# A change to a kernel

A Trainium2 kernel in Tile for eight cores. Each change is traced through the code before it is run; then its result is given, and at the end why.

## The inputs

From the reference program:

~~~python
kernel_name = 'mk_xattn_ffn_d2_seqx_r8_916309'
~~~

The reference program's inputs, by name, type and shape, before any split over the cores:

~~~text
x: bfloat16 [32, 64, 128]
ctx_1024: bfloat16 [32, 64, 128]
L0_xattn_Wq: bfloat16 [128, 128]
L0_xattn_bq: bfloat16 [128]
L0_xattn_Wk: bfloat16 [128, 128]
L0_xattn_bk: bfloat16 [128]
L0_xattn_Wv: bfloat16 [128, 128]
L0_xattn_bv: bfloat16 [128]
L0_xattn_Wo: bfloat16 [128, 128]
L0_xattn_bo: bfloat16 [128]
L0_ffn_w_gate: bfloat16 [128, 8]
L0_ffn_w_g: bfloat16 [8, 128, 176]
L0_ffn_w_u: bfloat16 [8, 128, 176]
L0_ffn_w_d: bfloat16 [8, 176, 128]
L1_xattn_Wq: bfloat16 [128, 128]
L1_xattn_bq: bfloat16 [128]
L1_xattn_Wk: bfloat16 [128, 128]
L1_xattn_bk: bfloat16 [128]
L1_xattn_Wv: bfloat16 [128, 128]
L1_xattn_bv: bfloat16 [128]
L1_xattn_Wo: bfloat16 [128, 128]
L1_xattn_bo: bfloat16 [128]
L1_ffn_gate_w: bfloat16 [128, 8]
L1_ffn_W1: bfloat16 [8, 128, 512]
L1_ffn_b1: bfloat16 [8, 512]
L1_ffn_W2: bfloat16 [8, 512, 128]
L1_ffn_b2: bfloat16 [8, 128]
~~~

## The kernel

This version passes the check below.

~~~python
import contextlib
import functools
import numpy as np
import concourse.bass as bass
from concourse import mybir
from concourse.kernels.custom_comms.operand import DstId, remote_transfer
from concourse.libnrt import (
    TRN2_NUM_CORES_PER_NODE,
    PhysicalAddress,
    get_dma_mask_from_physical,
    logical_to_physical_core_id,
)
ACT = mybir.ActivationFunctionType
ALU = mybir.AluOpType
AX = mybir.AxisListType
BF = mybir.dt.bfloat16
F16 = mybir.dt.float16
F32 = mybir.dt.float32
U32 = mybir.dt.uint32
EPS = 1e-5
FILL = {}
NODE = TRN2_NUM_CORES_PER_NODE
@functools.cache
def _routes(node):
    phys = [logical_to_physical_core_id(lg, node, trn_type="TRN2") for lg in range(NODE)]
    to0 = [get_dma_mask_from_physical(p, phys[lg - lg % 8]) for lg, p in enumerate(phys)]
    return {p: (lg % 8, phys[lg - lg % 8], to0[lg], sum(m.bit_count() for m in to0[lg - lg % 8:lg - lg % 8 + 8]))
            for lg, p in enumerate(phys)}
def input_shard_spec():
    eight = ("core_a", "core_b", "hbm")
    return {"x": (eight, None, None), "ctx_1024": (eight, None, None)}
def _consts():
    p = np.arange(128)
    mv = np.zeros((128, 2, 32), np.float16)
    for i in range(2):
        for c in range(32):
            mv[:, i, c] = (c // 8) == 2 * i + p // 64
    m8 = np.zeros((128, 8), np.float16)
    for j in range(8):
        m8[:, j] = (p // 8) % 8 == j
    return np.ascontiguousarray(np.concatenate([mv.reshape(128, 64), m8], axis=1))
def kernel(tc, ins, outs):
    nc = tc.nc
    mask_d = nc.inline_tensor(_consts(), name="masks")
    out = outs[0]
    pid = nc.sync.partition_id()
    NC0, NC1 = 11, 32
    RS8 = float(1.0 / np.sqrt(8.0))
    with contextlib.ExitStack() as es:
        cp = es.enter_context(tc.sbuf_pool(name="cp", bufs=1))
        cur = [0]
        class PerStream:
            def __init__(self, name, bufs):
                self.pools = [es.enter_context(tc.sbuf_pool(name=f"{name}{t}", bufs=bufs)) for t in range(2)]
            def tile(self, shape, dt, name):
                return self.pools[cur[0]].tile(shape, dt, name=f"{name}q{cur[0]}", tag=name)
        wk = PerStream("wk", 4)
        hp_ = PerStream("hp", 3)
        hq_ = PerStream("hq", 8)
        pres = es.enter_context(tc.psum_pool(name="pres", bufs=1))
        pools = [es.enter_context(tc.psum_pool(name=f"pst{t}", bufs=3)) for t in range(2)]
        npe = [0]
        fills, banks = {}, {}
        def fill(out):
            name = out.tensor.name
            bank, fresh = banks[name]
            banks[name] = (bank, False)
            fills[npe[0]] = [
                nc.tensor.matmul(bank, lhsT=wz[:, 0:128], rhs=wz[:, 0:bank.shape[1]], start=fresh, stop=True,
                                 skip_group_check=True).ins for _ in range(FILL.get(npe[0], 0))]
            npe[0] += 1
        def mm(out, **kw):
            fill(out)
            return nc.tensor.matmul(out, **kw)
        def tr(out, in_, ident_):
            fill(out)
            return nc.tensor.transpose(out, in_, ident_)
        def big(t, shape, dt, name):
            raw = pools[t].tile([128, 512], F32, name=f"{name}s{t}", tag=f"big{t}")
            banks[raw[:].tensor.name] = (raw[:, 0:256], True)
            n = int(np.prod(shape[1:]))
            v = raw[:, 0:n] if dt == F32 else raw[:].bitcast(dt)[:, 0:n]
            return v if len(shape) == 2 else v.rearrange("p (a b) -> p a b", a=shape[1])
        wz = cp.tile([128, 256], BF, name="wz")
        nc.vector.memset(wz[:], 0.0)
        epst = cp.tile([128, 1], F32, name="epst")
        nc.vector.memset(epst[:], EPS)
        x_sb = cp.tile([128, 2, 128], BF, name="x_sb")
        ctx_sb = cp.tile([128, 2, 128], BF, name="ctx_sb")
        c16 = cp.tile([128, 128], F16, name="c16t")
        msk = cp.tile([128, 72], F16, name="msk")
        wn = [cp.tile([128, 4, 128], BF, name=f"wn{l}") for l in range(2)]
        bro = [cp.tile([128, 4, 128], BF, name=f"bro{l}") for l in range(2)]
        for l in range(2):
            nc.vector.memset(bro[l][:], 0.0)
        ones = cp.tile([128, 256], BF, name="ones")
        nc.vector.memset(ones[:], 1.0)
        wgate = [cp.tile([128, 8], BF, name=f"wgate{l}") for l in range(2)]
        gbc = cp.tile([128, 8], BF, name="gbc")
        wg = cp.tile([128, 8, 176], BF, name="wg")
        wu = cp.tile([128, 8, 176], BF, name="wu")
        wd = cp.tile([128, NC0, 128], BF, name="wd")
        w1 = cp.tile([128, 8, 512], BF, name="w1")
        w1b = cp.tile([128, 8, 512], BF, name="w1b")
        w1e = cp.tile([128, 8, 512], BF, name="w1e")
        w2 = cp.tile([128, NC1, 128], BF, name="w2")
        b2s = cp.tile([128, 128], BF, name="b2s")
        nc.vector.memset(c16[:], 0.0)
        nc.gpsimd.affine_select(out=c16[:], in_=c16[:], pattern=[[-1, 128]], compare_op=ALU.not_equal, fill=1.0, base=0,
                                channel_multiplier=1)
        nc.gpsimd.memset(b2s[:], 0.0)
        evs = [cp.tile([64, 8, 256], BF, name=f"every{t}") for t in range(2)]
        mhalf = cp.tile([128, 1], F32, name="mhalf")
        nc.gpsimd.memset(mhalf[:], -0.5)
        tokview = lambda a: a.rearrange("b s d -> (b s) d").rearrange("(t p) d -> p t d", p=128)
        ld = nc.sync.dma_start
        def ld_w(l, i, n, q=ld):
            return q(out=wn[l][:, i, :], in_=ins[f"L{l}_xattn_{n}"][:, :])
        def ld_b(l, i, n, q=ld):
            return q(out=bro[l][0:1, i, :], in_=ins[f"L{l}_xattn_{n}"].rearrange("(o d) -> o d", o=1))
        xv = ins["x"].rearrange("b s d -> (b s) d").rearrange("(t p o) d -> o p t d", p=64, o=2)
        for o in range(2):
            ld(out=x_sb[64 * o:64 * o + 64, :, :], in_=xv[o])
        ld(out=ctx_sb[:], in_=tokview(ins["ctx_1024"]))
        first = []
        nc.gpsimd.dma_start(out=msk[:], in_=mask_d[:, :])
        ld_w(0, 0, "Wk")
        ld_w(0, 1, "Wq")
        ld_b(0, 0, "bk")
        ld_b(0, 1, "bq")
        ld_w(0, 2, "Wv")
        ld_b(0, 2, "bv")
        ld_w(0, 3, "Wo")
        ld_b(0, 3, "bo")
        ld(out=wgate[0][:], in_=ins["L0_ffn_w_gate"][:, :])
        ld(out=wg[:], in_=ins["L0_ffn_w_g"].rearrange("e d m -> d e m"))
        for i, n in enumerate(("Wk", "Wq", "Wv", "Wo")):
            ld_w(1, i, n)
        ld(out=wu[:], in_=ins["L0_ffn_w_u"].rearrange("e d m -> d e m"))
        for i, n in enumerate(("bk", "bq", "bv", "bo")):
            ld_b(1, i, n)
        ld(out=wd[:], in_=ins["L0_ffn_w_d"].rearrange("e m d -> (e m) d").rearrange("(p c) d -> p c d", p=128))
        W1 = ins["L1_ffn_W1"]
        for q in range(2):
            ld(out=w1[:, 4 * q:4 * q + 4, :], in_=W1[4 * q:4 * q + 4].rearrange("e d f -> d e f"))
            ld(out=w1b[:, 4 * q:4 * q + 4, :],
               in_=W1[4 * q:4 * q + 4, 127:128, :].rearrange("e o f -> o e f").to_broadcast([128, 4, 512]))
        ld(out=w1e[127:128, :, :], in_=ins["L1_ffn_b1"].rearrange("(o e) f -> o e f", o=1))
        ld(out=wgate[1][:], in_=ins["L1_ffn_gate_w"][:, :])
        ld(out=gbc[:], in_=ins["L1_ffn_gate_w"][127:128, :].to_broadcast([128, 8]))
        ld(out=b2s[0:128:16, :], in_=ins["L1_ffn_b2"][:, :])
        ld(out=w2[:], in_=ins["L1_ffn_W2"].rearrange("e m d -> (e m) d").rearrange("(p c) d -> p c d", p=128))
        ident = c16[:]
        mv = msk[:, 0:64].rearrange("p (i c) -> p i c", i=2)
        m8 = cp.tile([128, 8, 64], F16, name="m8")
        nc.gpsimd.tensor_copy(out=m8[:], in_=msk[:, 64:72].unsqueeze(2).to_broadcast([128, 8, 64]))
        id32 = cp.tile([128, 128], F32, name="id32")
        nc.gpsimd.tensor_copy(out=id32[:], in_=ident)
        v4 = [cp.tile([128, 16, 2, 32], F16, name=f"v4_{l}") for l in range(2)]
        nc.gpsimd.memset(v4[0][:], 0.0)
        kb = [cp.tile([128, 4, 64], F16, name=f"kb{l}") for l in range(2)]
        k8 = [cp.tile([128, 4, 8, 64], F16, name=f"k8_{l}") for l in range(2)]
        wT = [cp.tile([128, 4, 128], BF, name=f"wT{l}") for l in range(2)]
        xres = [pres.tile([128, 512], F32, name=f"xres{t}") for t in range(2)]
        for t in range(2):
            banks[xres[t][:].tensor.name] = (xres[t][:, 0:128], True)
        def res(t):
            return xres[t][:, 0:128]
        def acc(t, lhsT, rhs, start=False):
            return mm(res(t), lhsT=lhsT, rhs=rhs, start=start, stop=True, skip_group_check=True)
        seen = {"x0": [], "s": [], "x1": [], "g": []}
        pre = {}
        def preload(ph, prev, name):
            with contextlib.ExitStack() as e2:
                for i in (seen[prev] if prev else first):
                    e2.enter_context(tc.issue_after(i.ins))
                pre[ph] = nc.scalar.preload_act_table_set(name)
        def act(ph, **kw):
            with tc.issue_after(pre[ph].ins):
                i = nc.scalar.activation(**kw)
            seen[ph].append(i)
        def layernorm(src, xn, ncol, mode):
            st = wk.tile([128, 6], F32, name="st")
            ag = wk.tile([128, 2], F32, name="ag")
            rstd = wk.tile([128, 1], F32, name="rstd")
            nc.vector.bn_stats(out=st[:], in_=src)
            yield
            nc.vector.bn_aggr(out=ag[:], in_=st[:])
            ve = wk.tile([128, 1], F32, name="ve")
            yield
            if mode != "P":
                act(mode, out=ve[:], in_=ag[:, 1:2], func=ACT.Ln, bias=epst[:])
                act(mode, out=rstd[:], in_=ve[:], func=ACT.Exp, scale=-0.5)
            else:
                nc.vector.tensor_scalar_add(out=ve[:], in0=ag[:, 1:2], scalar1=EPS)
                nc.gpsimd.tensor_tensor(out=rstd[:], in0=ve[:], in1=mhalf[:], op=ALU.pow)
            yield
            nc.vector.tensor_scalar(out=xn[:, 0:ncol], in0=src[:, 0:ncol], scalar1=ag[:, 0:1], scalar2=rstd[:],
                                    op0=ALU.subtract, op1=ALU.mult)
        def w_prep(l, t, a, eng):
            pw = big(t, [128, 2, 128], F32, "pw")
            for i in range(2):
                mm(pw[:, i, :], lhsT=wn[l][:, 2 * a + i, :], rhs=ident, start=True, stop=True)
            eng(out=wT[l][:, 2 * a:2 * a + 2, :], in_=pw[:])
        def k_prep(l, t):
            pk = big(t, [128, 256], F32, "pk")
            mm(pk[:], lhsT=bro[l][:, 0, :], rhs=ones[:], start=True, stop=False)
            mm(pk[:], lhsT=wT[l][:, 0, :], rhs=ctxT[:], start=False, stop=True)
            nc.scalar.copy(out=kb[l][:], in_=pk[:].rearrange("p (b k) -> p b k", b=4))
        def k_mask(l, t):
            if l == 0:
                nc.vector.tensor_tensor(out=k8[l][:, 2 * t:2 * t + 2, :, :],
                                        in0=kb[l][:, 2 * t:2 * t + 2, :].unsqueeze(2).to_broadcast([128, 2, 8, 64]),
                                        in1=m8[:].unsqueeze(1).to_broadcast([128, 2, 8, 64]), op=ALU.mult)
                return
            for b in (2 * t, 2 * t + 1):
                for j in (0, 4):
                    nc.gpsimd.tensor_tensor(out=k8[l][:, b, j:j + 4, :],
                                            in0=kb[l][:, b, :].unsqueeze(1).to_broadcast([128, 4, 64]),
                                            in1=m8[:, j:j + 4, :], op=ALU.mult)
        def v_prep(l, t, engs):
            pv = big(t, [128, 4, 128], F32, "pv")
            mm(pv[:], lhsT=ones[:, 0:128], rhs=bro[l][:, 2, :].unsqueeze(1).to_broadcast([128, 4, 128]),
                             start=True, stop=False, skip_group_check=True)
            for b in range(4):
                for u in range(2):
                    mm(pv[64 * u:64 * u + 64, b, :], lhsT=ctxT[:, 64 * b:64 * b + 64], rhs=wT[l][:, 2, :],
                                     start=False, stop=True, skip_group_check=True)
            for i in range(2):
                for u in range(2):
                    c = 8 * (2 * i + u)
                    eng = nc.scalar.copy if engs[2 * i + u] == "A" else nc.vector.tensor_copy
                    eng(out=v4[l][64 * u:64 * u + 64, :, i, c:c + 8],
                        in_=pv[64 * u:64 * u + 64].rearrange("p b (g c) -> p (b g) c", g=4)[:, :, c:c + 8])
        def attention(l, t, src, mode):
            xn = wk.tile([128, 128], F16, name="xn")
            yield from layernorm(src, xn, 128, mode)
            pt = big(t, [128, 128], F16, "pt")
            tr(pt[:], xn[:], ident)
            yield
            xnT = wk.tile([128, 128], F16, name="xnTa")
            nc.vector.tensor_copy(out=xnT[:], in_=pt[:])
            pq = big(t, [128, 128], F32, "pq")
            mm(pq[:], lhsT=bro[l][:, 1, :], rhs=ones[:, 0:128], start=True, stop=False)
            mm(pq[:], lhsT=wT[l][:, 1, :], rhs=xnT[:], start=False, stop=True)
            yield
            qT = wk.tile([128, 128], F16, name="qT")
            nc.vector.tensor_copy(out=qT[:].rearrange("p (b o k) -> p b o k", b=2, o=2),
                                  in_=pq[:].rearrange("p (o b k) -> p b o k", b=2, o=2))
            yield
            nm = wk.tile([128, 2, 8], F16, name="nm")
            p = wk.tile([128, 8, 128], F16, name="p")
            Ss = []
            for G in range(2):
                S = big(t, [128, 8, 64], F32, "S")
                Ss.append(S)
                for b2 in range(2):
                    mm(S[64 * b2:64 * b2 + 64, :, :],
                                     lhsT=qT[64 * G:64 * G + 64, 64 * b2:64 * b2 + 64],
                                     rhs=k8[l][64 * G:64 * G + 64, 2 * t + b2, :, :], start=True, stop=True)
            def scores_t(G):
                ST = big(t, [128, 4, 128], F32, "ST")
                first = True
                for i in range(4):
                    for b2 in range(2):
                        mm(ST[:, i, 64 * b2:64 * b2 + 64],
                                         lhsT=k8[l][64 * G:64 * G + 64, 2 * t + b2, 2 * i:2 * i + 2, :],
                                         rhs=qT[64 * G:64 * G + 64, 64 * b2:64 * b2 + 64], start=first, stop=False,
                                         skip_group_check=True)
                        first = False
                return ST
            def sub_max(G, ST):
                for i in range(4):
                    for u in range(2):
                        c = 2 * i + u
                        im = mm(ST[64 * u:64 * u + 64, i, :], lhsT=nm[:, G, c:c + 1].to_broadcast([128, 64]),
                                         rhs=ident, start=False, stop=True, skip_group_check=True)
                act(("x0", "x1")[l], out=p[:, 4 * G:4 * G + 4, :], in_=ST[:], func=ACT.Exp, scale=RS8)
            def pv(G, od):
                for g in (2 * G, 2 * G + 1):
                    for i in range(2):
                        h = 2 * g + i
                        mm(od[32 * g:32 * g + 32, 1, :], lhsT=mv[:, i, :], rhs=p[:, h, :], start=(i == 0),
                                         stop=(i == 1), skip_group_check=True)
                    for b2 in range(2):
                        for i in range(2):
                            h = 2 * g + i
                            io = mm(od[32 * g:32 * g + 32, 0, 64 * b2:64 * b2 + 64],
                                             lhsT=v4[l][:, 4 * (2 * t + b2) + g, i, :],
                                             rhs=p[:, h, 64 * b2:64 * b2 + 64], start=False, stop=(i == 1),
                                             skip_group_check=True)
                return io
            ST0 = scores_t(0)
            yield
            nc.vector.tensor_reduce(out=nm[:, 0, :], in_=Ss[0][:], axis=AX.X, op=ALU.max, negate=True)
            sub_max(0, ST0)
            ST1 = scores_t(1)
            yield
            nc.vector.tensor_reduce(out=nm[:, 1, :], in_=Ss[1][:], axis=AX.X, op=ALU.max, negate=True)
            sub_max(1, ST1)
            yield
            od = big(t, [128, 2, 128], F32, "od")
            pv(0, od)
            yield
            pv(1, od)
            lnd = wk.tile([128, 128], F32, name="lnd")
            rd = wk.tile([128, 128], F32, name="rd")
            act(("x0", "x1")[l], out=lnd[:], in_=od[:, 1, :], func=ACT.Ln)
            act(("x0", "x1")[l], out=rd[:], in_=lnd[:], func=ACT.Exp, scale=-1.0)
            yield
            oT = wk.tile([128, 128], F16, name="oT")
            nc.vector.tensor_tensor(out=oT[:].rearrange("p (o b k) -> p b o k", b=2, o=2),
                                    in0=od[:, 0, :].rearrange("p (b o k) -> p b o k", b=2, o=2),
                                    in1=rd[:].rearrange("p (b o k) -> p b o k", b=2, o=2), op=ALU.mult)
            acc(t, ones[:, 0:128], bro[l][:, 3, :])
            acc(t, oT[:], wT[l][:, 3, :])
            yield
        def top2(lg):
            mx = wk.tile([128, 8], F32, name="mx")
            nc.vector.max(out=mx[:], in_=lg[:])
            return mx
        def bias_mask(ph, lg, mx):
            nb = wk.tile([128, 1], F32, name="nb")
            nc.vector.tensor_scalar(out=nb[:], in0=mx[:, 0:1], scalar1=mx[:, 1:2], scalar2=-0.5, op0=ALU.add, op1=ALU.mult)
            th = wk.tile([128, 8], F32, name="th")
            act(ph, out=th[:], in_=lg[:], func=ACT.Tanh, bias=nb[:])
            hm = wk.tile([128, 8], F32, name="hm")
            nc.vector.tensor_scalar(out=hm[:], in0=lg[:], scalar1=mx[:, 1:2], scalar2=0.5, op0=ALU.is_ge, op1=ALU.mult)
            return th, hm
        def gates(t, th, hm):
            gr = wk.tile([128, 8, 16], F16, name="gr")
            nc.vector.scalar_tensor_tensor(out=gr[:], in0=th[:].unsqueeze(2).to_broadcast([128, 8, 16]), scalar=1.0,
                                           in1=hm[:].unsqueeze(2).to_broadcast([128, 8, 16]), op0=ALU.add, op1=ALU.mult)
            pg = big(t, [128, 128], F32, "pg")
            mm(pg[:], lhsT=gr[:], rhs=ident, start=True, stop=True)
            return pg
        def gate_copy(pg):
            G = wk.tile([128, 128], BF, name="G")
            nc.vector.tensor_copy(out=G[:], in_=pg[:])
            return G
        def bc(G, n):
            return G[:].unsqueeze(1).to_broadcast([128, n, 128])
        def ffn0(t, mode):
            xn = wk.tile([128, 128], F32, name="xn32")
            yield from layernorm(res(t), xn, 128, mode)
            pt = big(t, [128, 128], F32, "pt32")
            tr(pt[:], xn[:], id32[:])
            yield
            xnT = wk.tile([128, 128], F16, name="xnT")
            xnT32 = wk.tile([128, 128], F32, name="xnT32")
            nc.vector.tensor_copy(out=xnT[:], in_=pt[:])
            nc.scalar.copy(out=xnT32[:], in_=pt[:])
            wgv = wg[:].rearrange("p e m -> p (e m)").rearrange("p (q c) -> p c q", c=NC0)
            wuv = wu[:].rearrange("p e m -> p (e m)").rearrange("p (q c) -> p c q", c=NC0)
            GRP = ((0, 4), (4, 4), (8, 3))
            def up(wv, j, name):
                c0, n = GRP[j]
                ps = big(t, [128, 4, 128], F32, name)
                for c in range(n):
                    mm(ps[:, c, :], lhsT=wv[:, c0 + c, :], rhs=xnT[:], start=True, stop=True)
                return ps
            def silu(j, pg_):
                n = GRP[j][1]
                sl = hp_.tile([128, 4, 128], BF, name="s")
                act("s", out=sl[:, 0:n, :], in_=pg_[:, 0:n, :], func=ACT.Silu)
                return sl
            def mul_u(j, sl, pu_):
                n = GRP[j][1]
                su = hp_.tile([128, 4, 128], BF, name="su")
                nc.vector.tensor_mul(out=su[:, 0:n, :], in0=sl[:, 0:n, :], in1=pu_[:, 0:n, :])
                return su
            def down(j, su, G):
                c0, n = GRP[j]
                h = hp_.tile([128, 4, 128], BF, name="h")
                nc.vector.tensor_mul(out=h[:, 0:n, :], in0=su[:, 0:n, :], in1=bc(G, n))
                for c in range(n):
                    i_d = acc(t, h[:, c, :], wd[:, c0 + c, :])
                return i_d
            pg0 = up(wgv, 0, "pg_")
            yield
            lg = big(t, [128, 8], F32, "lg")
            mm(lg[:], lhsT=xnT32[:], rhs=wgf[0][:], start=True, stop=True)
            s0 = silu(0, pg0)
            pu0 = up(wuv, 0, "pu_")
            mx = top2(lg)
            yield
            th, hm = bias_mask("s", lg, mx)
            pg1 = up(wgv, 1, "pg_")
            s1 = silu(1, pg1)
            yield
            pgt = gates(t, th, hm)
            su0 = mul_u(0, s0, pu0)
            yield
            G = gate_copy(pgt)
            pu1 = up(wuv, 1, "pu_")
            pg2 = up(wgv, 2, "pg_")
            s2 = silu(2, pg2)
            yield
            down(0, su0, G)
            su1 = mul_u(1, s1, pu1)
            pu2 = up(wuv, 2, "pu_")
            yield
            down(1, su1, G)
            su2 = mul_u(2, s2, pu2)
            yield
            down(2, su2, G)
            yield
        def ffn1(t, mode):
            xn = wk.tile([128, 128], F16, name="xn1")
            nc.gpsimd.memset(xn[:, 127:128], 1.0)
            yield from layernorm(res(t), xn, 127, mode)
            pt = big(t, [128, 128], F16, "pt1")
            tr(pt[:], xn[:], ident)
            yield
            xnT = wk.tile([128, 128], F16, name="xnT1")
            nc.vector.tensor_copy(out=xnT[:], in_=pt[:])
            w1v = w1e[:].rearrange("p e m -> p (e m)").rearrange("p (q c) -> p c q", c=NC1)
            def up(j):
                pz = big(t, [128, 4, 128], F32, "pz")
                for c in range(4):
                    mm(pz[:, c, :], lhsT=w1v[:, 4 * j + c, :], rhs=xnT[:], start=True, stop=True)
                a = hq_.tile([128, 4, 128], BF, name="a")
                act("g", out=a[:], in_=pz[:], func=ACT.Gelu)
                return a
            def down(j, a, G):
                h = hq_.tile([128, 4, 128], BF, name="h1")
                nc.vector.tensor_mul(out=h[:], in0=a[:], in1=bc(G, 4))
                for c in range(4):
                    acc(t, h[:, c, :], w2[:, 4 * j + c, :])
            lg = big(t, [128, 8], F32, "lg")
            mm(lg[:], lhsT=xnT[:], rhs=wgf[1][:], start=True, stop=True)
            a = [up(0)]
            mx = top2(lg)
            yield
            th, hm = bias_mask("g", lg, mx)
            a.append(up(1))
            yield
            pgt = gates(t, th, hm)
            a.append(up(2))
            yield
            G = gate_copy(pgt)
            acc(t, G[:], b2s[:])
            for j in range(8):
                down(j, a[j], G)
                if j + 3 < 8:
                    a.append(up(j + 3))
                if j == 7:
                    nc.vector.tensor_copy(out=ys[t][:, 0, :], in_=xres[t][0:64, 0:128])
                    nc.scalar.copy(out=ys[t][:, 1, :], in_=xres[t][64:128, 0:128])
                yield
        def run(g, n=1):
            cur[0] = int(g is B)
            for _ in range(n):
                next(g)
        ys = [cp.tile([64, 2, 128], BF, name=f"y{t}") for t in range(2)]
        wgf = [cp.tile([128, 8], F32, name="wgf0"), cp.tile([128, 8], F16, name="wgf1")]
        ctxT = cp.tile([128, 256], BF, name="ctxT")
        def stream(t):
            yield from attention(0, t, x_sb[:, t, :], "x0")
            yield from ffn0(t, ("x0", "P")[t])
            yield from attention(1, t, res(t), ("P", "x1")[t])
            yield from ffn1(t, ("x1", "P")[t])
        ET = mybir.EngineType
        if True:
            preload("x0", None, "natural_log_exp_and_others")
            A, B = stream(0), stream(1)
            for t in range(2):
                acc(t, ident, x_sb[:, t, :], start=True)
            for _ in range(3):
                run(A)
            pc = big(0, [128, 2, 128], F32, "pc")
            for t in range(2):
                mm(pc[:, t, :], lhsT=ctx_sb[:, t, :], rhs=ident, start=True, stop=True)
            nc.scalar.copy(out=ctxT[:], in_=pc[:].rearrange("p t d -> p (t d)"))
            for _ in range(3):
                run(B)
            w_prep(0, 0, 0, nc.scalar.copy)
            k_prep(0, 0)
            run(A, 3)
            k_mask(0, 0)
            run(B, 3)
            k_mask(0, 1)
            w_prep(0, 1, 1, nc.scalar.copy)
            v_prep(0, 1, "AAAA")
            nc.gpsimd.tensor_copy(out=wgf[0][:], in_=wgate[0][:])
            nc.gpsimd.memset(v4[1][:], 0.0)
            for c in 'AAAABABABABABsAwBABApBABABABAkBA0BABA1BeABABABABABABABABABABABABABABgABABABABABABABABABABABABABBBB':
                if c == "A":
                    run(A)
                elif c == "B":
                    run(B)
                elif c == "s":
                    preload("s", "x0", "silu_and_others")
                elif c == "e":
                    preload("x1", "s", "natural_log_exp_and_others")
                elif c == "g":
                    preload("g", "x1", "gelu_and_others")
                elif c == "w":
                    w_prep(1, 0, 0, nc.scalar.copy)
                    w_prep(1, 0, 1, nc.scalar.copy)
                elif c == "k":
                    k_prep(1, 0)
                    v_prep(1, 0, "AAAA")
                elif c in "01":
                    k_mask(1, int(c))
                elif c == "p":
                    nc.gpsimd.tensor_sub(out=wgf[1][:], in0=wgate[1][:], in1=gbc[:])
                    for q in range(16):
                        sl = (slice(0, 127), q // 2, slice(256 * (q % 2), 256 * (q % 2) + 256))
                        nc.gpsimd.tensor_sub(out=w1e[sl], in0=w1[sl], in1=w1b[sl])
        blk = nc.cur_bb.bb.instructions
        NS = mybir.DependencyInfo(mybir.DependencyClass.NoSync, mybir.DependencyReason.DATA)
        seqs = {e: [i for i in blk if i.engine == e] for e in (ET.PE, ET.DVE, ET.Activation, ET.Pool)}
        print("COUNTS", {str(e): len(v) for e, v in seqs.items()})
        for e, v in seqs.items():
            print("ORD", e, " ".join(i.name for i in v))
        with tc.collective(replica_groups=[list(range(8))], shared_outs=[e[:] for e in evs], sems=2) as cc:
            for t in range(2):
                recv = cc.sems[t]
                for arm in tc.SwitchCoreId([ET.Pool], n=NODE if _routes(0) == _routes(1) else 4 * NODE):
                    rank, to, engines, arrivals = _routes(arm.node_id_4 & 1)[arm.pa.phys]
                    pa = PhysicalAddress.from_phys(to)
                    cc.remote_dma_fused([remote_transfer(
                        dst_ids=[DstId(rid=pa.rid, pnc=pa.pnc)], dma_engine_mask=engines, remote_sem=recv.sem,
                        src=ys[t][:].rearrange("p o d -> p (o d)"), dst=evs[t][:, rank, :])])
                    if rank == 0:
                        cc.wait_inc(recv, arrivals, acquire=[evs[t][:]])
        ov = out.rearrange("b s d -> (b s) d").rearrange("(r t p o) d -> t p r (o d)", r=8, t=2, o=2)
        with tc.If(pid == 0):
            for t in range(2):
                nc.sync.dma_start(out=ov[t], in_=evs[t][:])
~~~

## The check

Each version is built for the chip and then run in the instruction-level simulator with its race detector on. The run must end, and the outputs must be finite and agree with the reference within bounds. A version can fail by a data race, a semaphore race, a deadlock, NaN or inf, wrong values, a read of memory that it has not written, or a refusal by the build. The simulator fills memory that was never written with NaN and refuses most reads of bytes that still belong to an earlier tile. Tile gives a tile its slot at its first write; tiles of one tag take their slots in the order in which the code first writes them, while other ready work may be reordered; a deadlock over slots is found when the kernel is built.

## Change 1, to the kernel above

~~~diff
--- before.py
+++ after.py
@@ -18,7 +18,7 @@
 F32 = mybir.dt.float32
 U32 = mybir.dt.uint32
 EPS = 1e-5
-FILL = {}
+FILL = {0: 14, 2: 1, 4: 1, 7: 1, 13: 2, 14: 1, 153: 9, 154: 2, 158: 1, 167: 8, 211: 2, 222: 12, 229: 2, 238: 2, 340: 2, 352: 1, 366: 4, 367: 3, 376: 2}
 NODE = TRN2_NUM_CORES_PER_NODE
 @functools.cache
 def _routes(node):
@@ -26,6 +26,37 @@
     to0 = [get_dma_mask_from_physical(p, phys[lg - lg % 8]) for lg, p in enumerate(phys)]
     return {p: (lg % 8, phys[lg - lg % 8], to0[lg], sum(m.bit_count() for m in to0[lg - lg % 8:lg - lg % 8 + 8]))
             for lg, p in enumerate(phys)}
+PE_ORDER = (
+    (0, 7), (8, 1), (7, 1), (11, 2), (9, 2), (13, 4), (113, 1), (151, 1), (25, 2), (17, 8), (27, 2), (73, 4),
+    (29, 8), (45, 8), (37, 8), (53, 8), (77, 8), (97, 8), (61, 12), (85, 12), (105, 8), (115, 20), (147, 2),
+    (114, 1), (149, 2), (135, 12), (153, 1), (152, 1), (154, 15), (173, 7), (169, 4), (180, 1), (191, 1), (181,
+    2), (200, 3), (183, 8), (192, 4), (203, 4), (196, 4), (207, 4), (212, 3), (211, 1), (215, 7), (226, 3),
+    (222, 4), (236, 2), (330, 1), (238, 1), (229, 7), (239, 12), (252, 8), (251, 1), (260, 31), (292, 1), (291,
+    1), (293, 1), (302, 12), (294, 8), (322, 8), (314, 8), (332, 8), (331, 1), (364, 1), (340, 24), (366, 6),
+    (365, 1), (372, 9), (387, 4), (381, 1), (400, 4), (382, 1), (412, 4), (391, 5), (425, 4), (383, 4), (442,
+    4), (396, 4), (404, 8), (421, 4), (438, 4), (454, 4), (416, 5), (434, 4), (466, 4), (450, 4), (478, 4),
+    (462, 4), (474, 4), (429, 5), (486, 4), (446, 4), (458, 4), (470, 4), (482, 4), (490, 12),
+)
+DVE_ORDER = (
+    (3, 2), (2, 1), (0, 2), (5, 2), (8, 1), (7, 1), (9, 2), (14, 1), (11, 1), (15, 1), (12, 2), (16, 5), (22,
+    1), (21, 1), (23, 2), (26, 1), (25, 1), (28, 1), (27, 1), (29, 1), (31, 1), (30, 1), (32, 1), (36, 1), (33,
+    3), (37, 2), (41, 1), (40, 1), (39, 1), (44, 1), (42, 1), (45, 1), (43, 1), (48, 1), (47, 1), (46, 1), (50,
+    1), (53, 1), (49, 1), (56, 1), (52, 1), (51, 1), (58, 1), (55, 1), (60, 1), (54, 1), (57, 1), (62, 1), (59,
+    1), (61, 1), (64, 1), (63, 1), (66, 1), (65, 1), (67, 2), (70, 1), (69, 1), (71, 2), (74, 1), (76, 1), (73,
+    1), (77, 1), (79, 1), (75, 1), (78, 1), (81, 1), (80, 1), (82, 5), (88, 1), (91, 1), (87, 1), (93, 1), (96,
+    1), (89, 1), (98, 1), (90, 1), (92, 1), (100, 1), (94, 1), (102, 1), (95, 1), (97, 1), (103, 1), (99, 1),
+    (101, 1), (104, 5),
+)
+ACT_ORDER = (
+    (0, 2), (4, 1), (2, 2), (5, 10), (17, 1), (15, 2), (18, 1), (24, 2), (22, 1), (19, 1), (23, 1), (20, 2),
+    (26, 6), (37, 1), (32, 1), (38, 1), (33, 4), (39, 11), (53, 2), (50, 3), (56, 1), (55, 1), (57, 3), (61, 1),
+    (60, 1), (64, 1), (62, 1), (66, 1), (63, 1), (68, 1), (65, 1), (67, 1), (69, 3), (73, 1), (72, 1), (74, 1),
+)
+POOL_ORDER = (
+    (4, 1), (0, 2), (6, 1), (9, 1), (7, 1), (2, 1), (5, 1), (37, 1), (3, 1), (38, 1), (8, 1), (27, 1),
+    (17, 1), (11, 1), (14, 1), (12, 2), (35, 1), (23, 1), (30, 1), (28, 1), (36, 1), (31, 1), (10, 1), (29, 1),
+    (22, 1), (32, 1), (25, 1), (19, 1), (26, 1), (33, 2), (24, 1), (16, 1), (20, 2), (15, 1), (18, 1), (39, 1),
+)
 def input_shard_spec():
     eight = ("core_a", "core_b", "hbm")
     return {"x": (eight, None, None), "ctx_1024": (eight, None, None)}
@@ -508,12 +539,18 @@
                     for q in range(16):
                         sl = (slice(0, 127), q // 2, slice(256 * (q % 2), 256 * (q % 2) + 256))
                         nc.gpsimd.tensor_sub(out=w1e[sl], in0=w1[sl], in1=w1b[sl])
-        blk = nc.cur_bb.bb.instructions
         NS = mybir.DependencyInfo(mybir.DependencyClass.NoSync, mybir.DependencyReason.DATA)
-        seqs = {e: [i for i in blk if i.engine == e] for e in (ET.PE, ET.DVE, ET.Activation, ET.Pool)}
-        print("COUNTS", {str(e): len(v) for e, v in seqs.items()})
-        for e, v in seqs.items():
-            print("ORD", e, " ".join(i.name for i in v))
+        filler = {i.name for v in fills.values() for i in v}
+        for eng, runs in ((ET.PE, PE_ORDER), (ET.DVE, DVE_ORDER), (ET.Activation, ACT_ORDER), (ET.Pool, POOL_ORDER)):
+            traced = [i for i in nc.cur_bb.bb.instructions if i.engine == eng and i.name not in filler]
+            chain = []
+            for f, n in runs:
+                for k in range(f, f + n):
+                    if eng == ET.PE:
+                        chain += fills[k]
+                    chain.append(traced[k])
+            for before, after in zip(chain, chain[1:]):
+                tc.add_manual_dep(after, before.name, NS, reason="issue order")
         with tc.collective(replica_groups=[list(range(8))], shared_outs=[e[:] for e in evs], sems=2) as cc:
             for t in range(2):
                 recv = cc.sems[t]
~~~

### Trace

1. Hunks. (a) `FILL = {}` becomes 19 keys, so `fill` issues zero matmuls from `wz` into the target's bank (`raw[:, 0:256]`, or `xres[t][:, 0:128]`). (b) Four order tables are added for PE, DVE, Activation and Pool. (c) The listing code is replaced by `add_manual_dep` chains of class NoSync. Tags `big0`/`big1` (3 banks each), `wk`, `hp` and `hq` see a new first-write order. Semaphores, shapes and the collective are untouched.

2. Numbering of PE. `acc` takes 0,1; `pc` 2,3; `pw` 4,5; `pk` 6,7; A's `tr` 8 and `pq` 9,10; B's 11 and 12,13; `pw` 14,15; `pv` 16-24. A's scores: S 25-28, ST0 29-36, max 37-44, ST1 45-52, max 53-60, `od` 61-72 and 85-96. B: 73-84, 97-112, 115-122, 123-146. `acc` 113,114 and 151,152. Layer 1's `pw` 147-150.

3. Continuing: A's ffn0 has `tr` 153, pg0 154-157, lg 158, pu0 159-162, pg1 163-166, gates 168, pu1/pg2 173-179. B's has 167, 169-172, 191-195, 203-206, 211, 215-221. `pk`/`pv` take 180-190. The last `down` of B ends at 501, so 502 in all. `(490, 12)` ends at 501. Walking the table finds each index once, out-of-order ones (113, 151, 330, 364) included.

4. Can a filler erase data? Without `start`, it overwrites with zero where the bit is clear. The Trainium skill's PSUM page says a `first_mm` matmul clears the bits of the whole bank in its quadrants. A filler in the middle of `up`, whose four matmuls each have `start=True`, would therefore zero earlier columns. Each key must be placed.

5. Keys 2, 4, 14, 153, 154, 158, 167, 211, 340, 366, 367 and 376 are the first matmul of their tile (`pc`, `pw`, `pw`, `pt32`, `pg_`, `lg`, B's `pt32`, B's `pg`, B's `od`, `pt1`, `lg`, `pg`). There `fresh` is True, nothing is in the bank yet, and the real matmul or transpose overwrites afterwards. Key 0 is fresh on xres0.

6. Keys 7, 13, 238 are the second matmul of `pk` or `pq`. The first, `start=True, stop=False`, set the bits of its columns, so zeros are added there; `pq`'s unused columns 128-255 take zeros. Keys 222 and 229 are `acc` of B into xres1, whose bits were set by index 1: zero is added.

7. Key 352 is the risky one: the first matmul of `pv(1, od)`, bank not fresh. The filler covers all four quadrants. Quadrants 0 and 1 were finished by 340-351: per g, `start=(i == 0)` cleared once, then columns 128-255 and both halves of 0-127 were written, so every bit is set and zero is added. Quadrants 2 and 3 hold zeros from key 340's fillers, and 352's own start clears quadrant 2. The chain has `(340, 24)`, so 351 precedes the filler. Closed.

8. Do the PE table and the three banks deadlock? First writes in `big0` follow code order: 2,4,6,8,9,25,27,29,45,61,147,149,153,154,158,159,163,168,173,177,180,182,200,236. ST1 (45) is written before max 37-44, with S0, S1, ST0 live. It needs S0 back, which DVE 18 (reduce) frees; that reads only 25,26. `od` 61 takes S1's bank after DVE 19.

9. Middle: 180 (`pk`) comes with pu1 and pg2 live; the third bank is free after silu1, `mul_u` (DVE 36) and `gate_copy` (38), none needing later PE work. 182 and 200 need pu1 (DVE 41), pg2 (ACT 31) or `pk` (ACT 32). In `big1`, 290, 292, 291, 293 still first-writes S0 then S1. 322 precedes 314 but needs only reduce 68.

10. DVE numbering: 0-4 memsets, 5 `c16`, 6/7 A's stats, and on to 108 for B's `ys` copy; `(104, 5)` ends at 108. Crossings: 22 before 21, where 22 needs S1 of B (75,76), early on PE. 26 before 25, and PE has 153 before 152: consistent. 64 before 63, and PE has 252 before 251: consistent. 76 before 73: 366 lies after 363 and before 365.

11. DVE tail: 94 needs gates 416, behind 454, which needs DVE 98, issued earlier. 103 (`ys` of A) precedes 99; it needs 478-481, and 478 needs 102. PE has 478 before 429. No cycle. `hq_` has 8 slots for 8 `a` tiles, so A's ups may run ahead of its downs.

12. ACT: 0 preload, 75 in all, matching the tail `(74, 1)`. Are A's Ln/Exp (22,23), traced after preload `s` (21), given the wrong table? The table runs 24,25,22,19,23,20,21, so all logs come before the switch. Likewise 53,54,50,51 precede the gelu preload 52, taking `g` between B's step 35 and A's step 39, which the table fits. 24,25 need 147-150; 149's bank is freed by exp 14. 37 before 32: 169 needs no `kb`.

13. Pool: visible calls number 39 with the DMA, while the table holds 40 distinct entries, 0-39. One builder-emitted instruction near `affine_select` (the pair `(0, 2)`) fits: 4 is then the mask DMA, 27 B's pow, 28-35 masks, 36 A's pow, 37 and 38 the `xn1` memsets, 39 the last pow. A shift otherwise would still need the lowering, which is not printed.

14. Under that reading, 35 waits for `kb` (ACT 32), which waits on no later Pool work, since `wgf0` (8) and pow 27 are earlier. 36 needs DVE 56, reached without k8. Masks 28-31 end at 29 before `big0` needs 239. All w1e subtractions precede 39 and wait only for DMAs.

15. Early accumulations: 330 adds the bias to xres0 after 237. A's layernorm reads `res(t)` last at DVE 58, which 236 already needs. 364 follows 331, after B's tr 251. 113 and 151 come early, but layer 0's source is `x_sb`. The sums into xres0 and those into xres1 each keep their order; they only move against the work on other tiles.

16. New names: `wz` is memset by DVE 0, tracked as a read. NoSync edges add order only and remove no wait, so no race opens. `filler` excludes the extra matmuls, keeping indices aligned with `fills[k]`.

17. Weighing: no fault was found. The riskiest access is the filler at 352, closed by `start=(i == 0)` with `(340, 24)`. A residual doubt is Pool's count. The forecast is a pass.

Verdict before the run: it passes the check (chance of passing: 88 in 100).

### Result

The version passed the check.

## Why change 1 passed

A near version deadlocked:

~~~text
concourse.bass_interp.DeadlockException: Deadlock detected!
Core 0, ins I-156, InstRegisterMove from kernel.py::140 deadlocked waiting for instruction I-955, InstMemset from kernel.py::441 to start in instruction I-156
Core 0, ins I-154, InstTensorScalarAffineSelect from kernel.py::140 deadlocked waiting for instruction I-156, InstRegisterMove from kernel.py::140 to start in instruction I-154
Core 0, ins I-157, InstMemset from kernel.py::142 deadlocked waiting for instruction I-201, InstMemset from kernel.py::191 to start in instruction I-157
[cut]
~~~

From that version to this one:

~~~diff
--- before.py
+++ after.py
@@ -54,5 +54,5 @@
 )
 POOL_ORDER = (
-    (4, 1), (1, 1), (6, 1), (9, 1), (7, 1), (2, 1), (5, 1), (37, 1), (3, 1), (38, 1), (0, 1), (8, 1), (27, 1),
+    (4, 1), (0, 2), (6, 1), (9, 1), (7, 1), (2, 1), (5, 1), (37, 1), (3, 1), (38, 1), (8, 1), (27, 1),
     (17, 1), (11, 1), (14, 1), (12, 2), (35, 1), (23, 1), (30, 1), (28, 1), (36, 1), (31, 1), (10, 1), (29, 1),
     (22, 1), (32, 1), (25, 1), (19, 1), (26, 1), (33, 2), (24, 1), (16, 1), (20, 2), (15, 1), (18, 1), (39, 1),
~~~

In the near version it was the Pool chain that broke. The loop `for before, after in zip(chain, chain[1:])` makes every Pool instruction follow its table predecessor, so a table that contradicts a real dependency is a cycle. That rule comes from the code; the message, which is cut, shows three links of the cycle.

The 39 visible Pool calls and 40 table entries leave one instruction without a source line of its own: the message's I-156, `InstRegisterMove`, on the same line as I-154, the `affine_select`. The message says I-154 waits for I-156.

In the near version the table puts 1 second and 0 directly after 38. I-156 waits for the memset I-955, which matches 0 after 38, the second `xn1` memset. So 0, the index whose table predecessor is 38, is the register move, and 1 is the select. The select waits for 0, 0 waits for 38, and 38 waits through the chain for 1. I-157, the `b2s` memset (likely 2), waits for I-201, likely 7: the table's own predecessor, stuck behind 1.

Here `(0, 2)` issues 0 directly before 1, right after 4, the likely mask DMA, so the cycle is gone. The other three chains are unchanged between the two versions. The near version's effect on a chip is not run.

The trace in hindsight. The forecast was right. Two remarks were loose, and neither bears on the result. Step 1 says that the tags see a new first-write order, but within each tag the tables keep the code's order, as steps 8 and 9 rely on for the banks; only the interleaving between tags is new. Step 16 lists `wz` under new names, but the kernel before the change already made and cleared it. Step 13 decided the Pool side: recounted, the visible calls are 39 and the table has 40 entries, and it placed the extra one near `affine_select` at the pair `(0, 2)`. That rested on a guess about lowering that is not printed; the message's `InstRegisterMove` now supports it, and step 14 was built on it. The trace did not ask what splitting that pair would do, and ranked the filler at 352 as riskiest. The pass shows, for the simulator, that Pool has at least the 40 instructions the table names, since `traced[k]` would otherwise fail, and that the order tables are free of cycles.

To carry over. When a table of indices fixes an engine's issue order, identify every index, including instructions the builder adds such as a register move, and check that each stays ahead of the instruction that uses it.
